# Reordering the TensorE instruction stream inside the per-tile loop: value projection, router, attention scores, y1 transpose, bottleneck and context

A Trainium2 kernel in raw Bass, reviewed for correctness before it was run.

## The reference

~~~python
import numpy as np
import jax
import jax.numpy as jnp
def _softmax(x, axis=-1):
    return jax.nn.softmax(x, axis=axis)
def _gelu(x):
    return jax.nn.gelu(x, approximate=True)
def _silu(x):
    return jax.nn.silu(x)
def _sigmoid(x):
    return jax.nn.sigmoid(x)
def _layernorm(x, axis=-1, eps=1e-05):
    m = jnp.mean(x, axis=axis, keepdims=True)
    v = jnp.var(x, axis=axis, keepdims=True)
    return (x - m) / jnp.sqrt(v + eps)
def _scatter_add(tgt, idx, src, axis=0):
    return tgt.at[idx].add(src)
def _segment_sum(src, seg, n):
    return jax.ops.segment_sum(src, seg, n)
kernel_name = 'mk_perceiver_d1_seqx_r8_d314b1'
def setup_inputs(seed: int=0):
    np.random.seed(seed)
    _w = jnp.asarray
    def _rec_inputs():
        import jax
        import jax.numpy as jnp
        _rk = jax.random.key(seed)
        x = -0.000125 + 0.9999 * jax.random.normal(jax.random.fold_in(_rk, 1), (16, 32, 512), jnp.float32)
        _lenS = 32 - jax.random.randint(jax.random.fold_in(_rk, 7), (16,), 0, max(1, 32 // 4) + 1, jnp.int32)
        _lenS2 = 512 - jax.random.randint(jax.random.fold_in(_rk, 8), (16,), 0, max(1, 512 // 4) + 1, jnp.int32)
        _ctx_4096P = jax.random.normal(jax.random.fold_in(_rk, 11), (16, 16, 512), jnp.float32)
        _ctx_4096c = jax.random.dirichlet(jax.random.fold_in(_rk, 511), 0.3 * jnp.ones((16,), jnp.float32), (16, 512))
        _ctx_4096t = jnp.einsum('bsk,bkd->bsd', _ctx_4096c, _ctx_4096P)
        _ctx_4096t = _ctx_4096t * jax.lax.rsqrt(jnp.mean(jnp.square(_ctx_4096t)) + 1e-12) * 0.953939
        ctx_4096 = -5.72187e-05 + 0.999849 * (_ctx_4096t + 0.3 * jax.random.normal(jax.random.fold_in(_rk, 611), (16, 512, 512), jnp.float32))
        return (x, ctx_4096)
    x, ctx_4096 = _rec_inputs()
    def _L0_xattn_setup():
        import jax, jax.numpy as jnp
        import numpy as np
        QMIN = 0.0
        QMAX = 255.0
        def fake_quant(x, scale, zp):
            s = scale.reshape(())
            z = zp.reshape(())
            q = jnp.clip(jnp.round(x / s + z), QMIN, QMAX)
            return (q - z) * s
        key = jax.random.key(seed)
        k1, k2 = jax.random.split(key)
        B, M, K, N = (4, 256, 512, 512)
        x1 = jax.random.normal(k1, (B, M, K), dtype=jnp.float32)
        x2 = jax.random.normal(k2, (B, K, N), dtype=jnp.float32)
        x1_scale = jnp.full((1,), 8.0 / 255.0, dtype=jnp.float32)
        x1_zp = jnp.full((1,), 128.0, dtype=jnp.float32)
        x2_scale = jnp.full((1,), 8.0 / 255.0, dtype=jnp.float32)
        x2_zp = jnp.full((1,), 128.0, dtype=jnp.float32)
        return {'x1': x1, 'x2': x2, 'x1_scale': x1_scale, 'x1_zp': x1_zp, 'x2_scale': x2_scale, 'x2_zp': x2_zp}
    _L0_xattn_all = _L0_xattn_setup()
    _L0_xattn_in = {k: v for k, v in _L0_xattn_all.items() if k in ('x1_scale', 'x1_zp', 'x2_scale', 'x2_zp')}
    del _L0_xattn_all
    def _L0_attn_setup():
        import jax, jax.numpy as jnp
        import numpy as np
        HIDDEN = 512
        NUM_HEADS = 32
        HEAD_DIM = HIDDEN // NUM_HEADS
        def _fp8_roundtrip(x):
            return x.astype(jnp.float8_e4m3fn).astype(jnp.float32)
        key = jax.random.key(seed)
        ks = jax.random.split(key, 10)
        B, S = (2, 512)
        hidden_states = jax.random.normal(ks[0], (B, S, HIDDEN), dtype=jnp.float32)
        scale = 0.02
        def lin(kw, kb):
            w = jax.random.normal(kw, (HIDDEN, HIDDEN), dtype=jnp.float32) * scale
            b = jax.random.normal(kb, (HIDDEN,), dtype=jnp.float32) * scale
            return (w, b)
        wq, bq = lin(ks[1], ks[2])
        wk, bk = lin(ks[3], ks[4])
        wv, bv = lin(ks[5], ks[6])
        wl, bl = lin(ks[7], ks[8])
        wq, bq = (_fp8_roundtrip(wq), _fp8_roundtrip(bq))
        wk, bk = (_fp8_roundtrip(wk), _fp8_roundtrip(bk))
        wv, bv = (_fp8_roundtrip(wv), _fp8_roundtrip(bv))
        return {'hidden_states': hidden_states, 'wq': wq, 'bq': bq, 'wk': wk, 'bk': bk, 'wv': wv, 'bv': bv, 'wl': wl, 'bl': bl}
    _L0_attn_all = _L0_attn_setup()
    _L0_attn_in = {k: v for k, v in _L0_attn_all.items() if k in ('wq', 'bq', 'wk', 'bk', 'wv', 'bv', 'wl', 'bl')}
    del _L0_attn_all
    def _L0_ffn_setup():
        import jax, jax.numpy as jnp
        import numpy as np
        IN_F = 512
        OUT_F = 512
        RANK = 8
        NUM_EXPERTS = 64
        TOP_K = 16
        ROUTER_DIM = 16
        ALPHA = 32
        SCALING = ALPHA / TOP_K
        BOTTLENECK = NUM_EXPERTS * RANK
        key = jax.random.key(seed)
        ks = jax.random.split(key, 5)
        x = jax.random.normal(ks[0], (4, 512, IN_F), dtype=jnp.float32)
        bound_a = float(np.sqrt(6.0 / IN_F))
        A_w = jax.random.uniform(ks[1], (BOTTLENECK, IN_F), jnp.float32, -bound_a, bound_a)
        B_w = jax.random.normal(ks[2], (OUT_F, BOTTLENECK), dtype=jnp.float32) * 0.02
        Wq_w = jax.random.normal(ks[3], (ROUTER_DIM, IN_F), dtype=jnp.float32) * 0.02
        keys = jax.random.normal(ks[4], (NUM_EXPERTS, ROUTER_DIM), dtype=jnp.float32) * 0.01
        return {'x': x, 'A_w': A_w, 'B_w': B_w, 'Wq_w': Wq_w, 'keys': keys}
    _L0_ffn_all = _L0_ffn_setup()
    _L0_ffn_in = {k: v for k, v in _L0_ffn_all.items() if k in ('A_w', 'B_w', 'Wq_w', 'keys')}
    del _L0_ffn_all
    return {'x': x, 'ctx_4096': ctx_4096, 'L0_xattn_x1_scale': _L0_xattn_in['x1_scale'], 'L0_xattn_x1_zp': _L0_xattn_in['x1_zp'], 'L0_xattn_x2_scale': _L0_xattn_in['x2_scale'], 'L0_xattn_x2_zp': _L0_xattn_in['x2_zp'], 'L0_attn_wq': _L0_attn_in['wq'], 'L0_attn_bq': _L0_attn_in['bq'], 'L0_attn_wk': _L0_attn_in['wk'], 'L0_attn_bk': _L0_attn_in['bk'], 'L0_attn_wv': _L0_attn_in['wv'], 'L0_attn_bv': _L0_attn_in['bv'], 'L0_attn_wl': _L0_attn_in['wl'], 'L0_attn_bl': _L0_attn_in['bl'], 'L0_ffn_A_w': _L0_ffn_in['A_w'], 'L0_ffn_B_w': _L0_ffn_in['B_w'], 'L0_ffn_Wq_w': _L0_ffn_in['Wq_w'], 'L0_ffn_keys': _L0_ffn_in['keys']}
def reference(x, ctx_4096, L0_xattn_x1_scale, L0_xattn_x1_zp, L0_xattn_x2_scale, L0_xattn_x2_zp, L0_attn_wq, L0_attn_bq, L0_attn_wk, L0_attn_bk, L0_attn_wv, L0_attn_bv, L0_attn_wl, L0_attn_bl, L0_ffn_A_w, L0_ffn_B_w, L0_ffn_Wq_w, L0_ffn_keys):
    import jax
    import jax.numpy as jnp
    def _L0_xattn_ref(x1, x2, x1_scale, x1_zp, x2_scale, x2_zp):
        import jax, jax.numpy as jnp
        import numpy as np
        QMIN = 0.0
        QMAX = 255.0
        def fake_quant(x, scale, zp):
            s = scale.reshape(())
            z = zp.reshape(())
            q = jnp.clip(jnp.round(x / s + z), QMIN, QMAX)
            return (q - z) * s
        q1 = fake_quant(x1, x1_scale, x1_zp)
        q2 = fake_quant(x2, x2_scale, x2_zp)
        return jnp.matmul(q1, q2)
    def _L0_attn_ref(hidden_states, wq, bq, wk, bk, wv, bv, wl, bl):
        import jax, jax.numpy as jnp
        import numpy as np
        HIDDEN = 512
        NUM_HEADS = 32
        HEAD_DIM = HIDDEN // NUM_HEADS
        def _fp8_roundtrip(x):
            return x.astype(jnp.float8_e4m3fn).astype(jnp.float32)
        B, S, E = hidden_states.shape
        H, D = (NUM_HEADS, HEAD_DIM)
        q = (hidden_states @ wq.T + bq).reshape(B, S, H, D)
        k = (hidden_states @ wk.T + bk).reshape(B, S, H, D)
        v = (hidden_states @ wv.T + bv).reshape(B, S, H, D)
        latent = hidden_states @ wl.T + bl
        scores = jnp.einsum('bshd,bstd->bsht', q, k) / np.sqrt(D).astype(np.float32)
        probs = jax.nn.softmax(scores, axis=-1)
        context = jnp.einsum('bsht,bstd->bshd', probs, v).reshape(B, S, E)
        return context
    def _L0_ffn_ref(x, A_w, B_w, Wq_w, keys):
        import jax, jax.numpy as jnp
        import numpy as np
        IN_F = 512
        OUT_F = 512
        RANK = 8
        NUM_EXPERTS = 64
        TOP_K = 16
        ROUTER_DIM = 16
        ALPHA = 32
        SCALING = ALPHA / TOP_K
        BOTTLENECK = NUM_EXPERTS * RANK
        q = jnp.einsum('bsd,rd->bsr', x, Wq_w)
        scores = jnp.einsum('bsr,er->bse', q, keys)
        top_vals, top_idx = jax.lax.top_k(scores, TOP_K)
        top_w = jax.nn.softmax(top_vals, axis=-1)
        gate = jnp.sum(jax.nn.one_hot(top_idx, NUM_EXPERTS, dtype=top_w.dtype) * top_w[..., None], axis=-2)
        z = jnp.einsum('bsd,nd->bsn', x, A_w)
        z = z.reshape(*z.shape[:-1], NUM_EXPERTS, RANK)
        z_gated = (z * gate[..., None]).reshape(*z.shape[:-2], BOTTLENECK)
        out = jnp.einsum('bsn,on->bso', z_gated, B_w) * SCALING
        return out
    x = x + _L0_xattn_ref(_layernorm(x, axis=-1), ctx_4096, L0_xattn_x1_scale, L0_xattn_x1_zp, L0_xattn_x2_scale, L0_xattn_x2_zp)
    x = x + _L0_attn_ref(_layernorm(x, axis=-1), L0_attn_wq, L0_attn_bq, L0_attn_wk, L0_attn_bk, L0_attn_wv, L0_attn_bv, L0_attn_wl, L0_attn_bl)
    x = x + _L0_ffn_ref(_layernorm(x, axis=-1), L0_ffn_A_w, L0_ffn_B_w, L0_ffn_Wq_w, L0_ffn_keys)
    return x
_drawn_inputs = setup_inputs
def setup_inputs(seed=0):
    import zlib
    import numpy as np
    out = dict(_drawn_inputs(seed))
    spreads = {}
    factors = {'L0_attn_wq': 8.0,
     'L0_attn_bq': 8.0,
     'L0_attn_wk': 8.0,
     'L0_attn_bk': 8.0,
     'L0_attn_wv': 8.0,
     'L0_attn_bv': 46.556,
     'L0_ffn_A_w': 8.0,
     'L0_ffn_B_w': 8.0,
     'L0_ffn_Wq_w': 8.0,
     'L0_ffn_keys': 8.0}
    for name, (base, spread) in spreads.items():
        noise = np.random.default_rng([zlib.crc32(name.encode()), seed]).standard_normal(out[name].shape)
        drawn = base * np.exp(spread * noise) if base else spread * noise
        out[name] = jnp.asarray(drawn.astype(out[name].dtype))
    for name, factor in factors.items():
        out[name] = (out[name] * factor).astype(out[name].dtype)
    return out
~~~

## The kernel before

This version passed the check below.

Parts that the change does not touch are left out, as marked.

~~~python
from contextlib import ExitStack
import concourse.bass as bass
from concourse import mybir
ALU = mybir.AluOpType
ACT = mybir.ActivationFunctionType
AX_X = mybir.AxisListType.X
F32 = mybir.dt.float32
BF16 = mybir.dt.bfloat16
U8 = mybir.dt.uint8
P = 128
Q = 32
LN_EPS = 1e-5
CENTER = 128.0
NEG = -3.0e38
S = Q // 2
SCALING = 2.0
RAW_SLOTS = 4
U8_SLOTS = 4
BF_SLOTS = 4
def view(ap, offset, dims):
    return bass.AP(ap.tensor, ap.offset + offset, [ap.ap[0]] + dims)
def build(nc, x, ctx, quant_in, biases_in, wqT, wkT, wvT, aT, bT, wrT, keysT, out):
    NB, L, D = x.shape
    TILES = NB * L // P
    BPT = P // L
    KC = D // P
    E, RD = keysT.shape[1], keysT.shape[0]
    RANK = aT.shape[1] // E
    H = 32
    HD = D // H
    HALF = KC // 2 * D
    LW = L + 1
    RS = 2 * BPT * LW
    assert L == Q and H == Q and HD == 16 and ctx.shape == (NB, D, D)
    with ExitStack() as stack:
        def sb(name, shape, dt=F32):
            return stack.enter_context(nc.sbuf_tensor(name, shape, dt))
        def ps(name, shape, dt=F32):
            return stack.enter_context(nc.psum_tensor(name, shape, dt))
        def sem(name):
            return stack.enter_context(nc.semaphore(name))
# ... lines 42 to 217 left out
        def _(sp):
            def load_ctx(n):
# ... lines 220 to 225 left out
                sp.dma_start(raw[:, n % RAW_SLOTS, :], ctx_dram[n]).then_inc(ctx_in[n % RAW_SLOTS], 16)
            def load_x(first, end, landed):
                sp.dma_start(x_sb[:, first:end, :], x_dram[:, first:end, :]).then_inc(landed, 16)
            load_x(0, 1, sem_x_in)
            for n in range(BPT):
# ... lines 231 to 466 left out
        def _(dve):
# ... lines 468 to 513 left out
            def finish_product(t):
# ... lines 515 to 521 left out
                for k in range(2):
                    G = 2 * BPT
# ... lines 524 to 747 left out
        def _(pe):
# ... lines 749 to 754 left out
                else:
                    pe.wait_ge(sem_h2T_ready, (t + 1) // 2)
                dst = ps_t[t % 2][:, 0:D // 2].bitcast(BF16)
                for c in range(KC):
                    last = nc.tensor.transpose(dst[:, c * P:(c + 1) * P], q1[:, t % 2, c::KC], ident_bf[:, :])
                last.then_inc(sem_q1_transposed, 1)
            def spread_biases():
                pe.wait_ge(sem_biases_in, 16)
                pe.wait_ge(sem_ones_row, 1)
                for i in range(3):
                    if i == 2:
                        pe.wait_ge(sem_bias_spread, 1)
                    nc.tensor.matmul((ps_a, ps_b)[i % 2][:, :], ones_row[:, :], bias_row[:, D * i:D * (i + 1)],
                                     start=True, stop=True).then_inc(sem_bias_row, 1)
            def product(t, first=0, end=BPT):
                if first == 0:
                    pe.wait_ge(sem_q1T_ready, t + 1)
                    if t >= 1:
                        pe.wait_ge(sem_y1_ready, 2 * t)
                for b in range(first, end):
                    n = BPT * t + b
                    pe.wait_ge(*centred(n))
                    for m in range(KC):
                        col = (m % 2) * BPT * LW + b * LW
                        for c in range(KC):
                            last = nc.tensor.matmul(ps1[:, m // 2, col:col + LW],
                                                    cbf[:, n % BF_SLOTS, c, m * P:(m + 1) * P],
                                                    q1T[:, t, c, b, :], start=(c == 0), stop=(c == KC - 1))
                    last.then_inc(sem_stage1_done, 1)
            def transpose_y1(t):
                pe.wait_ge(sem_y1_ready, 2 * (t + 1))
                if t == 0:
                    pe.wait_ge(sem_identity, 1)
                    pe.wait_ge(sem_q1T_ready, 1)
                if t == 1:
                    pe.wait_ge(sem_x1_ready, 1)
                if t >= 2:
                    pe.wait_ge(sem_h3T_ready, 2 * (t - 2) + 1)
                for c in range(KC):
                    last = nc.tensor.transpose(ps_t0[:, c * P:(c + 1) * P], y1T[:, c, :], ident[:, :])
                last.then_inc(sem_y1_transposed, 1)
            def transpose_h2(t):
                pe.wait_ge(sem_h2_ready, t + 1)
                if t == 1:
                    pe.wait_ge(sem_q1T_ready, 2)
                if t >= 2:
                    pe.wait_ge(sem_zgT_ready, 2 * (t - 1))
                for c in range(KC):
                    last = nc.tensor.transpose(ps_t1[:, c * P:(c + 1) * P], h2[:, c * P:(c + 1) * P], ident[:, :])
                last.then_inc(sem_h2_transposed, 1)
            def transpose_halves(src, ready, done, t):
                for half in range(2):
                    if ready is sem_z_gated:
                        pe.wait_ge(ready, 2 * t + half + 1)
                    elif half == 0:
                        pe.wait_ge(ready, t + 1)
                    for c in range(KC // 2):
                        channels = slice((KC // 2 * half + c) * P, (KC // 2 * half + c + 1) * P)
                        last = nc.tensor.transpose(ps_t[half][:, c * P:(c + 1) * P], src[:, channels], ident[:, :])
                    last.then_inc(done, 1)
            def transpose_h3(t):
                if t == 0:
                    pe.wait_ge(sem_q1T_ready, TILES)
                else:
                    pe.wait_ge(sem_zgT_ready, 2 * t)
                if t + 1 < TILES:
                    pe.wait_ge(sem_h2T_ready, t + 2)
                transpose_halves(h3, sem_h3_ready, sem_h3_transposed, t)
            def transpose_zg(t):
                pe.wait_ge(sem_x1_ready, min(t + 3, TILES))
                pe.wait_ge(sem_h3T_ready, 2 * (t + 1))
                transpose_halves(zg, sem_z_gated, sem_zg_transposed, t)
            def project(dst, aT, w, done, chunks=range(KC)):
                for c in chunks:
                    last = nc.tensor.matmul(dst[:, :], aT[:, c, :], w[:, c, :], start=(c == 0), stop=(c == KC - 1))
                if c == KC - 1:
                    last.then_inc(done, 1)
            def project_q(t, chunks=range(KC)):
                if chunks[0] == 0:
                    pe.wait_ge(sem_h2T_ready, t + 1)
                    if t == 0:
                        pe.wait_ge(sem_wq_in, 16)
                        pe.wait_ge(sem_bias_spread, 3)
                    if t == 1:
                        pe.wait_ge(sem_k_biased, 1)
                    if t >= 2:
                        pe.wait_ge(sem_z_gated, 2 * (t - 1))
                project(product_bank(0, t), h2T, wq, sem_q_done, chunks)
            def project_k(t):
                if t == 0:
                    pe.wait_ge(sem_wk_in, 16)
                if t == 1:
                    pe.wait_ge(sem_v_biased, 1)
                if t >= 2:
                    pe.wait_ge(sem_y_ready, t - 1)
                project(product_bank(1, t), h2T, wk, sem_k_done)
            def project_v(t, chunks):
                if chunks[0] == 0:
                    if t == 0:
                        pe.wait_ge(sem_wv_in, 16)
                    pe.wait_ge(sem_q_biased, t + 1)
                project(product_bank(2, t), h2T, wv, sem_v_done, chunks)
            def router_q(t):
                if t == 0:
                    pe.wait_ge(sem_router_in, 32)
                for c in range(KC):
                    if c % (KC // 2) == 0:
                        pe.wait_ge(sem_h3T_ready, 2 * t + 2 * c // KC + 1)
                    last = nc.tensor.matmul(ps1[0:RD, 0, RS:RS + P], wr[:, c, :], h3T[:, c, :], start=(c == 0),
                                            stop=(c == KC - 1))
                last.then_inc(sem_router_q_done, 1)
            def router_scores(t):
                pe.wait_ge(sem_router_q_ready, t + 1)
                nc.tensor.matmul(ps1[:, 1, RS:RS + E], router_qT[:, :], keys[:, :], start=True,
                                 stop=True).then_inc(sem_router_done, 1)
            def scores(t, part):
                if part == 0:
                    pe.wait_ge(sem_qT_ready, t + 1)
                    pe.wait_ge(sem_kT_ready, t + 1)
                    if t >= 1:
                        pe.wait_ge(sem_oT_ready, t)
                for i in range(S * part, S * (part + 1)):
                    for j in range(BPT):
                        rows = slice(Q * j, Q * j + HD)
                        last = nc.tensor.matmul(ps_att[Q * j:Q * j + H, i, :], qT[rows, i, :], kT[rows, i, :],
                                                start=True, stop=True)
                last.then_inc(sem_scores_done, 1)
            def context(t, part):
                if part == 0:
                    pe.wait_ge(sem_vT_ready, t + 1)
                pe.wait_ge(sem_eT_ready, 2 * t + part + 1)
                for i in range(S * part, S * (part + 1)):
                    for j in range(BPT):
                        rows = slice(Q * j, Q * (j + 1))
                        last = nc.tensor.matmul(ps_att[rows, i, 0:HD + 1], eT[rows, i, :], vT[rows, i, :],
                                                start=True, stop=True)
                if part == 1:
                    last.then_inc(sem_context_done, 1)
            def bottleneck(t, chunks):
                if chunks[0] == 0:
                    if t == 0:
                        pe.wait_ge(sem_a_in, 16)
                    if t + 1 < TILES:
                        pe.wait_ge(sem_k_biased, t + 2)
                    else:
                        pe.wait_ge(sem_y_ready, t)
                project(product_bank(3, t + 1), h3T, wa, sem_z_done, chunks)
            def output(t):
                pe.wait_ge(sem_zgT_ready, 2 * t + 1)
                if t == 0:
                    pe.wait_ge(sem_b_in, 16)
                pe.wait_ge(sem_v_biased, t + 2)
                project(product_bank(4, t + 1), zgT, wb, sem_out_done, range(0, KC // 2))
                pe.wait_ge(sem_zgT_ready, 2 * t + 2)
                project(product_bank(4, t + 1), zgT, wb, sem_out_done, range(KC // 2, KC))
            def last_output():
                for half in range(2):
                    for c in range(KC):
                        if half == 0 and c % (KC // 2) == 0:
                            pe.wait_ge(sem_zgT_ready, 2 * (TILES - 1) + 2 * c // KC + 1)
                        last = nc.tensor.matmul(product_bank(4 - half, TILES)[:, 0:D // 2], zgT[:, c, :],
                                                wb[:, c, D // 2 * half:D // 2 * (half + 1)], start=(c == 0),
                                                stop=(c == KC - 1))
                    last.then_inc(sem_out_done, 1)
            def keep_clock_up(count):
                for _ in range(count):
                    nc.tensor.matmul(ps1[:, 0, 512 - P:512], ident[:, :], ident[:, :], start=True, stop=True)
            first, second = range(0, KC // 2), range(KC // 2, KC)
            transpose_q1(0)
            spread_biases()
            product(0)
            transpose_y1(0)
            keep_clock_up(8)
            transpose_h2(0)
            project_q(0)
            transpose_q1(1)
            project_k(0)
            product(1, 0, BPT - 1)
            project_v(0, first)
            product(1, BPT - 1, BPT)
            project_v(0, second)
            transpose_y1(1)
            scores(0, 0)
            scores(0, 1)
            transpose_q1(2)
            transpose_h2(1)
            project_q(1, first)
            context(0, 0)
            project_q(1, second)
            context(0, 1)
            for u in range(1, TILES):
                if u >= 2:
                    project_q(u)
                if u + 1 < TILES:
                    product(u + 1)
                if u == 1:
                    transpose_q1(3)
                project_k(u)
                project_v(u, first)
                transpose_h3(u - 1)
                scores(u, 0)
                if u + 1 < TILES:
                    transpose_y1(u + 1)
                router_q(u - 1)
                project_v(u, second)
                router_scores(u - 1)
                scores(u, 1)
                if u + 1 < TILES:
                    bottleneck(u - 1, range(KC))
                    context(u, 0)
                    transpose_zg(u - 1)
                    output(u - 1)
                    transpose_h2(u + 1)
                    context(u, 1)
                else:
                    bottleneck(u - 1, first)
                    context(u, 0)
                    bottleneck(u - 1, second)
                    context(u, 1)
                    transpose_zg(u - 1)
                    output(u - 1)
                    keep_clock_up(16)
            t = TILES - 1
            transpose_h3(t)
            router_q(t)
            bottleneck(t, range(0, 1))
            router_scores(t)
            bottleneck(t, range(1, KC))
            transpose_zg(t)
            last_output()
_PLAIN = ["x", "ctx_4096"]
_QUANT = ["L0_xattn_x1_scale", "L0_xattn_x1_zp", "L0_xattn_x2_scale", "L0_xattn_x2_zp"]
_BIASES = ["L0_attn_bq", "L0_attn_bk", "L0_attn_bv"]
_TRANSPOSED = ["L0_attn_wq", "L0_attn_wk", "L0_attn_wv", "L0_ffn_A_w", "L0_ffn_B_w", "L0_ffn_Wq_w", "L0_ffn_keys"]
def kernel(**inputs):
    import numpy as _np
    import concourse.bacc as _bacc
    from concourse import mybir as _mybir
    from concourse.bass_utils import run_bass_kernel_spmd as _run
    nc = _bacc.Bacc("TRN2", target_bir_lowering=False, num_devices=1)
    arrays, args = {}, []
    laid = [(n, _np.asarray(inputs[n])) for n in _PLAIN]
    laid.append(("quant", _np.concatenate([_np.asarray(inputs[n]) for n in _QUANT])))
    laid.append(("biases", _np.stack([_np.asarray(inputs[n]) for n in _BIASES])))
    laid += [(n, _np.asarray(inputs[n]).T) for n in _TRANSPOSED]
    for name, a in laid:
        a = _np.ascontiguousarray(a)
        arrays[f"in_{name}_dram"] = a
        args.append(nc.dram_tensor(f"in_{name}_dram", a.shape, _mybir.dt.from_np(a.dtype), kind="ExternalInput").ap())
    out = nc.dram_tensor("out_0_dram", inputs["x"].shape, _mybir.dt.float32, kind="ExternalOutput").ap()
    build(nc, *args, out)
    r = _run(nc, [arrays], core_ids=[0])
    return r.results[0]["out_0_dram"]
~~~

## The change

The change reorders TensorE work in trips u = 1 to TILES-1 and leaves the other engines' programs alone. The second half of the value projection and the router query now run straight after the h3 transpose. This lets the router and its gate start without waiting for the next tile's y1. The y1 transpose moves behind both score halves, and the two context halves run back to back after the bottleneck, so TensorE should stall less.

~~~diff
--- before.py
+++ after.py
@@ -951,26 +951,24 @@
                     transpose_q1(3)
                 project_k(u)
                 project_v(u, first)
                 transpose_h3(u - 1)
+                project_v(u, second)
+                router_q(u - 1)
                 scores(u, 0)
-                if u + 1 < TILES:
-                    transpose_y1(u + 1)
-                router_q(u - 1)
-                project_v(u, second)
                 router_scores(u - 1)
                 scores(u, 1)
                 if u + 1 < TILES:
-                    bottleneck(u - 1, range(KC))
-                    context(u, 0)
+                    transpose_y1(u + 1)
+                bottleneck(u - 1, range(KC))
+                if u + 1 < TILES:
                     transpose_zg(u - 1)
                     output(u - 1)
                     transpose_h2(u + 1)
+                    context(u, 0)
                     context(u, 1)
                 else:
-                    bottleneck(u - 1, first)
                     context(u, 0)
-                    bottleneck(u - 1, second)
                     context(u, 1)
                     transpose_zg(u - 1)
                     output(u - 1)
                     keep_clock_up(16)
~~~

## The check

The check is the build for the chip, then a run in the instruction-level simulator with its race detector on. The run must end, and the outputs must be finite and agree with the reference within bounds. The ways it can end:

A. it passes
B. a data race: two accesses to the same memory (SBUF, PSUM or DRAM) that nothing orders, a PSUM bank conflict among them
C. a semaphore race: a wait that different increments can meet, or an increment or clear that is not ordered with a wait and can change what the wait sees
D. deadlock or hang: instructions wait on each other for ever, whether the build finds the cycle, the simulator stops, or the run times out
E. NaN or inf turns up in an output or on the way
F. wrong values: finite, but they differ from the reference by more than the check allows
G. a read of memory that was never written or still holds another tile's data, or an access out of bounds
H. the build refuses the kernel: no space, an operand or instruction that the hardware rules do not allow, or a check of the builder such as low-precision accumulation
I. the chip stops the program with an error

## The review, before the run

The diff adds no wait. Every ordering that came from the old program order must therefore still hold from the waits that now come first. TILES = 4, BPT = 4, LW = 33 and RS = 264.

**Product banks.** The order q(u), k(u), v(u), z(u-1), out(u-1) is unchanged. Each product still waits for the consumer of the one two places earlier: `sem_q_biased, t + 1`, `sem_k_biased, t + 2`, `sem_v_biased, t + 2`. Moving `project_v(u, second)` earlier adds no wait. No other group enters its bank between the halves. Safe.

**ps_t0 and ps_t1.** The relative order is still h3(u-1), y1(u+1), zg(u-1), h2(u+1). `transpose_y1` keeps `sem_h3T_ready, 2 * (t - 2) + 1`, or `sem_q1T_ready, 1` and `sem_x1_ready, 1` early on. `transpose_zg` keeps `sem_x1_ready, min(t + 3, TILES)`, and `transpose_h2` keeps the zgT wait. Safe.

**ps_att.** `scores` still waits for `sem_oT_ready`, and `context` for `sem_eT_ready, 2 * t + part + 1`. Only part 1 increments `sem_context_done`, so no engine can depend on context(u, 0) alone. Delaying it is harmless. The full bottleneck in the last trip still raises `sem_z_done` once.

**Counts.** Every call still runs once per tile, so increment totals are unchanged. Operands, shapes and arithmetic are unchanged too.

**ps1, the least trusted place.** `product(u + 1)` writes columns 0:264 of both banks. The DVE's `finish_product` then drains them, two `sem_y1_ready` increments per tile. `router_q(u - 1)` writes `ps1[0:RD, 0, RS:RS + P]`, which is columns 264:392 of bank 0. `router_scores` writes columns 264:328 of bank 1. The columns are disjoint but the banks are the same.

Neither router function waits on `sem_y1_ready`. In the old order, `transpose_y1(u + 1)` ran first and waited for `2 * (t + 1)` = 2(u+2), so both halves of tile u+1 had been drained. At u = 1 that value is 6.

In the new order the last y1 wait before `router_q(0)` is the one inside `product(2)`: `sem_y1_ready, 2 * t` = 4. That covers tile 1 only. At u = 2 the needed value is 8 and the observed one is 6. Trip 3 has no following product, so it is clean.

The waits left between `product(u + 1)` and `router_q(u - 1)` concern q_biased, k's bank, h2T, q1T or zgT, h3_ready and h3T_ready, and at u = 1 also q1_ready and router_in. None names tile u+1's y1. They help only if the unseen DVE program runs `finish_product(u + 1)` before whatever releases one of them. The old TensorE order placed h3 and scores(u, 0) ahead of y1, which suggests that y1 arrives later.

If so, TensorE writes bank 0, partitions 0-15, while VectorE reads bank 0 on all partitions, and nothing orders the two. The Trainium skill's PSUM page says two engines on one bank and 32-partition quadrant collide even on disjoint columns. `router_scores` writes bank 1 on all 128 partitions, also with no y1 wait for tile u+1 ahead of it, but `scores(u, 0)` stands before it and waits for `sem_qT_ready` and `sem_kT_ready`. The first `keep_clock_up(8)`, which also writes ps1 bank 0, sits after `transpose_y1(0)`. That fits the old placement being load-bearing.

**Deadlock.** Two of the new edges stand out. scores(u, 0) now waits for h3T(u-1) through `router_q`. `transpose_y1(u + 1)` now waits for `sem_router_q_ready, u` through `router_scores`. If one engine produces x1(u+1) before it copies the router query, a cycle closes: copy, x1, y1 transpose, router_scores, copy. An engine that runs exp of scores(u, 0) before draining h3T would close another. Following the old TensorE order, h3T would come before exp. The x1 against router copy order remains open, because that code is not shown.

**Other kinds.** No new buffer, uninitialised read or operand form appears. Reordering independent fp32 groups does not change values.

Chances: A 0.31, B 0.45, C 0.01, D 0.18, E 0.01, F 0.02, G 0.01, H 0.01, I 0.00.

Forecast: B

## The result

The version failed with a data race.

~~~text
PsumBankConflict: PSUM bank conflict (core 0): PE WRITE(ps1) and the earlier DVE READ(ps1) both use PSUM bank 0, partitions 0-31, and nothing orders them: the earlier instruction is DVE instruction #62 and engine PE is only synchronized with DVE instructions through #60. Two engines may not access one 2048-byte PSUM bank within the same 32-partition quadrant at the same time, reads included and whether or not their bytes overlap (here partitions 0-127 on DVE and 0-15 on PE): the bank is one single-ported RAM per partition and the hardware does not arbitrate. On trn2 the NEFF runs to completion and NRT reports TRAINIUM_NC_ERROR_TYPE_PSUM_COLLISION (NRT_EXEC_COMPLETED_WITH_ERR, code 1004), a colliding read can return corrupted data and a colliding Activation or DVE write is mostly dropped; measured for every pairing of a PE write, an Activation read or write and a DVE read or write in one block, clean across quadrants and across banks. Order the two with a semaphore wait, or put them on different banks. (neuron-cc's scheduler fences such pairs, in a pass concourse does not run; Tile serializes the accesses to each PSUM bank.)
Prior Instruction I-550 : DVE TensorTensor wait:S[y1_transposed]>=2 out=[dt.float32@y1T_set:[[512, 128], [1, 256]]] in=[dt.float32@ps1_set:[[1024, 128], [33, 8], [1, 32]], dt.float32@colsum_set:[[16, 128], [1, 8], [0, 32]]] op=AluOpType.add  update:S[y1_ready]++1
Current Instruction I-1380 :  PE Matmult wait:S[h3T_ready]>=1 out=[dt.float32@ps1_set+264:[[1024, 16], [1, 128]]] in=[dt.float32@h3T_set:[[512, 128], [1, 128]], dt.float32@wr_set:[[64, 128], [1, 16]]] start_tensor_calc=True stop_tensor_calc=False tile_size=(128, 32) tile_position=(0, 0) 
~~~

## The repair

A later version passed the same check. Against the failing version:

~~~diff
--- before.py
+++ after.py
@@ -947,24 +947,24 @@
                     project_q(u)
                 if u + 1 < TILES:
                     product(u + 1)
                 if u == 1:
                     transpose_q1(3)
                 project_k(u)
                 project_v(u, first)
                 transpose_h3(u - 1)
                 project_v(u, second)
+                if u + 1 < TILES:
+                    transpose_y1(u + 1)
                 router_q(u - 1)
                 scores(u, 0)
                 router_scores(u - 1)
                 scores(u, 1)
-                if u + 1 < TILES:
-                    transpose_y1(u + 1)
                 bottleneck(u - 1, range(KC))
                 if u + 1 < TILES:
                     transpose_zg(u - 1)
                     output(u - 1)
                     transpose_h2(u + 1)
                     context(u, 0)
                     context(u, 1)
                 else:
                     context(u, 0)
~~~

## Which parts matter

Each of these was run through the same check:

- only the part of the repair at lines 956 to 956 (from `router_q(u - 1)`) of the failing version: failed with a data race ("PsumBankConflict: PSUM bank conflict (core 0): PE WRITE(ps_t0) and the earlier DVE READ(ps_t0) both use PSUM bank 6, partitions 0-31, and nothing orders them: the earlier instruction is DVE instruction #69 and engine PE is only synchronized with DVE instructions through #66. Two engines may not access one 2048-byte PSUM bank within the same 32-partition quadrant at the same time, reads included and whether or not their bytes overlap (here partitions 0-127 on DVE and 0-127 on PE): the bank is one single-ported RAM per partition and the hardware does not a")
- only the part of the repair at lines 960 to 961 (from `if u + 1 < TILES:`) of the failing version: failed with a data race, as before

## Why

**The fault.** In `ps1` the product sums and the router results share banks. With BPT = 4 and LW = 33, `RS = 2 * BPT * LW` is 264. `product` fills columns 0 to 263 of both banks, and `router_q` writes `ps1[0:RD, 0, RS:RS + P]`, columns 264 to 391 of bank 0. The bytes are disjoint, but the bank is the same, and so is the quadrant of partitions 0-31.

`router_q` waits only for `sem_h3T_ready` (and for its weights at t = 0). In the old order its protection was borrowed. `transpose_y1(u + 1)` stood ahead of it and opens with `pe.wait_ge(sem_y1_ready, 2 * (t + 1))`. The change moved that call below `scores(u, 1)`.

**Matching the message.** The matmul waits `S[h3T_ready]>=1`. With `2 * t + 2 * c // KC + 1` that is t = 0, c = 0, so it is `router_q(0)` in trip u = 1. Its output `ps1_set+264` is `RS`.

The DVE instruction reads `ps1` from column 0, adds `colsum_set` and raises `y1_ready`. It waits `S[y1_transposed]>=2`, meaning two y1 transposes must have finished before `y1T` is overwritten. That fits the first half of tile 2, whose sums `product(2)` put there earlier in the same trip.

TensorE's last wait on that semaphore was inside `product(2)`: `sem_y1_ready, 2 * t` = 4, tiles 0 and 1 only. Draining tile 2 takes the count to 6. The wait on `h3T_ready` does not make up for it, because the tool finds PE synchronized through DVE #60 while the read is #62.

**The repair.** Inserting `transpose_y1(u + 1)` ahead of `router_q(u - 1)` makes TensorE wait for 2(u + 2), which is 6 at u = 1 and 8 at u = 2. Both halves of the tile are then drained before either router matmul writes. This is a real semaphore order, so it cures the race and does not merely silence the check.

Deleting the later copy only completes the move. That deletion alone still fails as before, since no wait for the y1 of tile u + 1 precedes `router_q(u - 1)`.

The insertion alone leaves two copies and fails on `ps_t0` instead. Up to the second copy in trip 1, TensorE's stream equals the repaired one, which passed. The new conflict therefore arises at or after that copy, and `router_q(0)` had already gone by. The second copy rewriting `ps_t0` while the DVE reads the first is the likely mechanism, though the printed text does not name the instruction.

The early `project_v(u, second)`, `router_q` ahead of `scores(u, 0)`, the whole bottleneck and the paired contexts all stay in the passing version. So none of them is the fault by itself.

**Not settled.** The report stops at bank 0 in trip 1. Whether `router_scores` in bank 1, or trip 2, would also have been reported is not shown. Nor is it shown whether the failing order would have deadlocked later.

## On a chip

Yes, if the two accesses overlap in time; the tool finds nothing that orders them. By the Trainium skill's page on PSUM, a TensorE write and a VectorE read in one bank and quadrant raise a collision error (status 1004) even on disjoint columns, and the read can return wrong data. Here that data would go into `y1T`, and so into the cross-attention result.

## The review in hindsight

The review was right, and named the bank, the trip and the missing count. The deciding step was to ask what each moved call had been waiting for on behalf of its neighbours: "In the old order, `transpose_y1(u + 1)` ran first and waited for `2 * (t + 1)` = 2(u+2)", against "`sem_y1_ready, 2 * t` = 4. That covers tile 1 only." The tool's matmul is the one predicted, on bank 0, partitions 0-15.

It also judged correctly that disjoint columns were no defence, because the hazard goes by bank and quadrant.

It left open whether the DVE program might drain tile 2 before whatever releases h3 or `h3T`, and kept 0.31 on a pass. The DVE code that decides this is in the lines left out, so the caution was fair. The message answers it: `S[h3T_ready]>=1` did not bring PE up to DVE #62.

Of the two cycles it feared, the one through `scores(u, 0)` waiting for h3T does not close: the passing version keeps `router_q` ahead of `scores(u, 0)`. The other was neither confirmed nor refuted. The race was reported first, and the repair removes the edge by which `transpose_y1` followed `router_scores`.

## What to carry to other kernels

When a call moves within one engine's in-order stream, list the waits it opens with and ask which later instructions relied on them without a wait of their own. For each PSUM write that now runs earlier, or ahead of a wait it used to follow, compare the highest semaphore count the engine has waited for with the count that marks the last access by another engine to the same bank and quadrant as done. Disjoint columns do not separate two engines in one bank. If a wait is borrowed from a neighbour, keep that wait ahead of the borrower when reordering, or give the borrower its own wait.
